# A change to a kernel

A Trainium2 kernel in raw Bass. Each change is traced through the code before it is run; then its result is given, and at the end why.

## The inputs

The reference program's inputs, by name, type and shape:

~~~text
x: float32 [4, 1024, 256]
cond_1024: float32 [4, 256]
ctx_1024: float32 [4, 77, 256]
L0_xcond_w_ada: float32 [256, 2304]
L0_xcond_b_ada: float32 [2304]
L0_xcond_w_qkv: float32 [256, 768]
L0_xcond_b_qkv: float32 [768]
L0_xcond_w_so: float32 [256, 256]
L0_xcond_b_so: float32 [256]
L0_xcond_w_q: float32 [256, 256]
L0_xcond_b_q: float32 [256]
L0_xcond_w_kv: float32 [256, 512]
L0_xcond_b_kv: float32 [512]
L0_xcond_w_co: float32 [256, 256]
L0_xcond_b_co: float32 [256]
L0_xcond_w_m1: float32 [256, 2048]
L0_xcond_b_m1: float32 [2048]
L0_xcond_w_m2: float32 [1024, 256]
L0_xcond_b_m2: float32 [256]
L1_xcond_ln_gamma: float32 [256]
L1_xcond_ln_beta: float32 [256]
L1_xcond_Wq: float32 [256, 256]
L1_xcond_Wk: float32 [256, 256]
L1_xcond_Wv: float32 [256, 256]
L1_xcond_router_W: float32 [768, 3]
L1_xcond_router_b: float32 [3]
L1_xcond_e_w1: float32 [3, 768, 512]
L1_xcond_e_b1: float32 [3, 512]
L1_xcond_e_w2: float32 [3, 512, 256]
L1_xcond_e_b2: float32 [3, 256]
L1_xcond_gate_w1: float32 [768, 256]
L1_xcond_gate_b1: float32 [256]
L1_xcond_gate_w2: float32 [256, 256]
L1_xcond_gate_b2: float32 [256]
L1_xcond_out_w: float32 [256, 256]
L1_xcond_out_b: float32 [256]
~~~

## The kernel

This version passes the check below. Parts that the changes do not touch are left out, as marked.

~~~python
from contextlib import ExitStack
import concourse.bass as bass
from concourse import mybir
F32 = mybir.dt.float32
BF16 = mybir.dt.bfloat16
ALU = mybir.AluOpType
ACT = mybir.ActivationFunctionType
AX = mybir.AxisListType
P = 128
NB, L, C = 4, 1024, 256
CB = C // P
WIN, SHIFT = 128, 64
# ... lines 13 to 16 left out
SLOTS, PAIR, PAR = 4, 2, 2
# ... lines 18 to 23 left out
RH = 2 * C
RB = RH // P
W1N = E * RH + C
# ... lines 27 to 32 left out
BANK_JOBS = [
# ... lines 34 to 37 left out
    ["pv0", "pv1", "h10", "xv0", "xv1"],
    ["ln3", "m1", "m3", "m5", "m7", "h01", "h11", "h21"],
    ["m0", "m2", "m4", "m6", "ln4", "h00", "h20", "hg"],
    ["mo", "ps", "wt", "rt", "e0", "e1", "e2", "g2"],
]
JOB = {name: (bank, i + (len(jobs) if name == "h10" else 0), len(jobs))
# ... lines 44 to 46 left out
for _name, _k in (("ada", 9 * CB), ("qkv", 3 * CB), ("q", CB), ("kv", 2 * CB), ("m1", 2 * HJ), ("gamma", CB),
                  ("beta", CB), ("e_b1", E * RB), ("gate_b1", CB), ("cond", NB * CB), ("e_b2", E * CB)):
# ... lines 49 to 51 left out
FIRST_ORDER = ["h00", "h01", "h10", "h11", "h20", "h21", "hg"]
TANH_ORDER = [f"m{j}" for j in range(HJ)] + FIRST_ORDER
# ... lines 54 to 60 left out
def bass_pixart_experts(nc, x, cond, ctx_in, w_ada, b_ada, w_qkv, b_qkv, w_so, b_so, w_q, b_q, w_kv, b_kv,
# ... lines 62 to 66 left out
    with ExitStack() as stack:
# ... lines 68 to 83 left out
        W2p = sb("W2p", [P, E * RB, C])
# ... lines 85 to 133 left out
        S = prob_or_scores[:, :].rearrange("p (t h c) -> p t h c", t=TILES, h=H)
# ... lines 135 to 146 left out
        hE = gT[:, :, :].rearrange("p (a k) t -> p a k t", a=2)
# ... lines 148 to 150 left out
        wT = sb("wT", [LC, UT])
# ... lines 152 to 178 left out
        full = [sem(f"full{i}") for i in range(8)]
# ... lines 180 to 187 left out
        tanh_done, half_gated, gated = sem("tanh_done"), sem("half_gated"), sem("gated")
# ... lines 189 to 202 left out
        def wait_full(eng, name, u):
            bank, i, n = JOB[name]
            eng.wait_ge(full[bank], u * n + (i + 1))
        def wait_drained(eng, name, u):
            bank, i, n = JOB[name]
            eng.wait_ge(drained[bank], u * n + (i + 2))
        def wait_free(eng, name, u):
            bank, i, n = JOB[name]
            eng.wait_ge(drained[bank], u * n + (i + 1))
# ... lines 212 to 218 left out
        col_loads = [("ada", b_ada, 9 * CB), ("qkv", b_qkv, 3 * CB), ("q", b_q, CB), ("kv", b_kv, 2 * CB), ("m1", b_m1, 2 * HJ),
                     ("gamma", gamma, CB), ("beta", beta, CB), ("e_b1", e_b1.rearrange("e r -> (e r)"), E * RB),
# ... lines 221 to 228 left out
        def part_loads(dst, part):
            k = slice(part * CB, (part + 1) * CB)
            return [(dst[:, :, e * RH:(e + 1) * RH], ew1[e][:, k, :]) for e in range(E)] + \
                   [(dst[:, :, E * RH:W1N], gw1[:, k, :])]
# ... lines 233 to 248 left out
        assert RB // 2 == CB
        block = stack.enter_context(nc.Block())
        @block.sync
        def _(sp):
# ... lines 253 to 284 left out
            sp.dma_start(ew2[:, :, :], e2_rows[:, 0:2 * RB, :]).then_inc(ew2_loaded, 16)
# ... lines 286 to 293 left out
            sp.dma_start(ew2[:, 0:RB, :], e2_rows[:, 2 * RB:3 * RB, :]).then_inc(ew2_loaded, 16)
# ... lines 295 to 319 left out
        def _(pe):
# ... lines 321 to 404 left out
            def fold_turn_second(e):
                pe.wait_ge(ew2_loaded, 16 if e < 2 else 32)
                src = e * RB if e < 2 else 0
                for h in range(CB):
                    bk = fold_bank(f"t{e}{h}")
                    for k in range(RB):
                        m = pe.transpose(bk[:, k * P:(k + 1) * P], ew2[:, src + k, h * P:(h + 1) * P], ident[:, :])
                    m.then_inc(fold_full, 1)
            def fold_second(e):
                pe.wait_ge(fold_read, FOLD_JOBS.index(f"t{e}1") + 1)
                for k2 in range(RB // 2):
# ... lines 416 to 460 left out
            def turn(name, src, u, sem_, per):
# ... lines 462 to 467 left out
                m.then_inc(full[JOB[name][0]], 1)
            def feature_major(name, w, c0, src, u):
# ... lines 470 to 475 left out
                m.then_inc(full[JOB[name][0]], 1)
            def bias_first(name, which):
                i = BIAS.index(which)
                lhsT = ones3 if i >= 3 else chooseB if which == "mo" else chooseA
                pe.matmul(bank_of(name)[:, :], lhsT[:, :], bias3[:, i:i + 1, :].to_broadcast([96, TILES, C]),
                          start=True, stop=False, skip_group_check=True)
            def token_major(name, src, w, nk, last=True):
# ... lines 483 to 487 left out
                m.then_inc(full[JOB[name][0]], 1)
# ... lines 489 to 495 left out
            def a_v(t, u):
# ... lines 497 to 501 left out
                if t == TILES - 1:
                    m.then_inc(full[JOB["v"][0]], 1)
            def a_scores(t, s, u):
# ... lines 505 to 512 left out
                m.then_inc(full[s], 1)
            def a_turn_probs(t, s, u):
# ... lines 515 to 518 left out
                m.then_inc(full[s], 1)
            def a_values(t, s, u):
# ... lines 521 to 528 left out
                if s == SLOTS - 1:
                    m.then_inc(full[4], 1)
            def a_turn_outputs(name, src, pv, u):
                wait_drained(pe, pv, u)
                wait_free(pe, name, u)
                bk = bank_of(name)
                for f in range(CB):
                    for t in range(TILES):
                        m = pe.transpose(bk[:, f * UT + t * P:f * UT + (t + 1) * P], src[:, t, f * P:(f + 1) * P], ident[:, :])
                m.then_inc(full[JOB[name][0]], 1)
            def a_project(turn_name, src, name, w, u):
                wait_free(pe, name, u)
                bias_first(name, name)
                wait_drained(pe, turn_name, u)
                token_major(name, src, w, CB)
            def a_turn_query(u):
                turn("ln2", xnA, u, normed[1], TILES)
            def a_query(u):
                wait_drained(pe, "ln2", u)
                feature_major("q2", Wq2, 0, hA, u)
            def a_cross_scores(t, s, u):
                if t == 0 and s == 0:
                    wait_drained(pe, "q2", u)
                wait_free(pe, f"c{t}{s}", u)
                r = slice(32 * s, 32 * s + 32)
                for j in range(PAIR):
                    m = pe.matmul(psum[s][:, j * PAR * LC:(j + 1) * PAR * LC].rearrange("p (e k) -> p e k", e=PAR),
                                  q2T[r, j, t * P:(t + 1) * P], kc[r, :, j, :], start=True, stop=True)
                m.then_inc(full[s], 1)
            def a_turn_picked(t, s, u):
                if s % 2 == 0:
                    pe.wait_ge(picked, u * (TILES * 2) + (2 * t + s // 2 + 1))
                wait_free(pe, f"y{t}{s}", u)
                for i in range(HPS):
                    m = pe.transpose(psum[s][0:LC, i * P:(i + 1) * P], Dx[:, t, s * HPS + i, :], ident[:, :])
                m.then_inc(full[s], 1)
            def a_cross_values(t, s, u):
                if s == 0:
                    wait_free(pe, f"xv{t}", u)
                wait_drained(pe, f"y{t}{s}", u)
                for i in range(HPS):
                    h = head(s, i)
                    m = pe.matmul(psum[4][:, h * DV:(h + 1) * DV], probT[0:LC, s, i, :], vc[:, h, :], start=True, stop=True)
                if s == SLOTS - 1:
                    m.then_inc(full[4], 1)
            def b_hidden(j, u):
                name = f"m{j}"
                if j == 0:
                    wait_drained(pe, "ln3", u)
                wait_free(pe, name, u)
                for half in range(2):
                    for k in range(CB):
                        c = half * HID + j * P
                        m = pe.matmul(bank_of(name)[:, half * UT:(half + 1) * UT], Wm1[:, k, c:c + P], hB[:, k, :],
                                      start=(k == 0), stop=(k == CB - 1))
                m.then_inc(full[JOB[name][0]], 1)
            def b_down(j, u):
                if j == 0:
                    wait_free(pe, "mo", u)
                    bias_first("mo", "mo")
                wait_drained(pe, f"m{j}", u)
                for t in range(TILES):
                    m = pe.matmul(psum[7][:, t * C:(t + 1) * C], gT[:, j, t * P:(t + 1) * P], Wm2_g[:, j, :],
                                  start=False, stop=(j == HJ - 1), skip_group_check=True)
                if j == HJ - 1:
                    m.then_inc(full[7], 1)
            def b_turn_normed(u):
                turn("ln4", xnB, u, normed[3], TILES)
            def b_proto_scores(u):
                wait_drained(pe, "ln4", u)
                wait_free(pe, "ps", u)
                for t in range(TILES):
                    for k in range(CB):
                        m = pe.matmul(psum[7][:, t * (LC + E):(t + 1) * (LC + E)], nxT[:, k, t * P:(t + 1) * P], GpR[:, k, :],
                                      start=(k == 0), stop=(k == CB - 1))
                m.then_inc(full[7], 1)
            def b_turn_weights(u):
                pe.wait_ge(proto_steps, u * 3 + 3)
                wait_free(pe, "wt", u)
                for t in range(TILES):
# ... lines 609 to 615 stand in the diff
                m.then_inc(full[7], 1)
            def b_first_nx(name, c0, u):
                wait_free(pe, name, u)
                for n in range(2):
                    for k in range(CB):
# ... lines 621 to 626 stand in the diff
                m.then_inc(full[JOB[name][0]], 1)
# ... lines 628 to 645 stand in the diff
                pe.wait_ge(gated, u * len(FIRST_ORDER) + len(FIRST_ORDER))
                token_major("g2", gs, Wg2, CB)
            def first_unit(u):
                pe.wait_ge(init_read, 9)
                a_turn_input(u)
                context_turned(0)
                a_k(u)
                a_q(u)
                context_keys(0)
                a_v(0, u)
                a_v(1, u)
                context_values(0)
                for s in range(SLOTS):
                    a_scores(0, s, u)
                fold_gates(1)
                for s in range(SLOTS):
                    a_turn_probs(0, s, u)
                fold_gates(2)
                for s in range(SLOTS):
                    a_scores(1, s, u)
                fold_gates(3)
                pe.wait_ge(readA, 3)
                for s in range(SLOTS):
                    a_values(0, s, u)
                fold_mlp_gates(0)
                for s in range(SLOTS):
                    a_turn_probs(1, s, u)
                fold_mlp_gates(1)
                for s in range(SLOTS):
                    a_values(1, s, u)
                fold_router()
                a_turn_outputs("o1", on, "pv1", u)
                fold_expert_biases()
                pe.wait_ge(prepared, 1)
                pe.wait_ge(gatedA, 4)
                a_project("o1", oT, "so", Wso_g, u)
                fold_turn_qk()
                fold_qk()
                a_turn_query(u)
                a_query(u)
                for t in range(TILES):
                    for s in range(SLOTS):
                        a_cross_scores(t, s, u)
                fold_anchor()
                fold_turn_second(0)
                for s in range(SLOTS):
                    a_turn_picked(0, s, u)
                fold_second(0)
                for s in range(SLOTS):
                    a_cross_values(0, s, u)
                fold_turn_second(1)
                fold_second(1)
                fold_turn_second(2)
                for s in range(SLOTS):
                    a_turn_picked(1, s, u)
                fold_second(2)
                for s in range(SLOTS):
                    a_cross_values(1, s, u)
                a_turn_input(u + 1)
                a_turn_outputs("o2", on2, "xv1", u)
                a_project("o2", oT2, "co", Wco_g, u)
                pe.wait_ge(wb_loaded, 16 * (len(wb_loads) + len(evidence_loads)))
                pe.wait_ge(prepared_b, 1)
            def both(ua, ub, first=None, last=None):
                a_k(ua)
                if first is not None:
                    for name in ("hg", "h21", "g2"):
                        wait_drained(pe, name, ub - 1)
                    wait_drained(pe, "xv1", ub)
                    alone(pe)
                    prep_b_context(first)
                if last is not None:
                    wait_drained(pe, "xv1", ub)
                    alone(pe)
                    context_turned(last)
                a_q(ua)
                if first is not None:
                    prep_b_evidence(first, 0)
                    prep_b_evidence(first, 1)
                if last is not None:
                    context_keys(last)
                a_v(0, ua)
                if first is not None:
                    prep_b_evidence(first, 2)
                    prep_b_evidence(first, 3)
                if last is not None:
                    context_values(last)
                a_scores(0, 0, ua)
                a_scores(0, 1, ua)
                a_v(1, ua)
                a_scores(0, 2, ua)
                a_scores(0, 3, ua)
                if first is not None:
                    pe.wait_ge(readB, first * 5 + 5)
                if last is not None:
                    pe.wait_ge(readA, last * 3 + 3)
                turn("ln3", xnB, ub, normed[2], TILES)
                a_turn_probs(0, 0, ua)
                b_hidden(0, ub)
                a_turn_probs(0, 1, ua)
                b_hidden(1, ub)
                a_turn_probs(0, 2, ua)
                a_turn_probs(0, 3, ua)
                a_scores(1, 0, ua)
                b_hidden(2, ub)
                a_scores(1, 1, ua)
                if first is not None:
                    pe.wait_ge(gatedB, first * HJ + HJ)
                b_down(0, ub)
                a_scores(1, 2, ua)
                a_scores(1, 3, ua)
                b_down(1, ub)
                b_hidden(3, ub)
                a_values(0, 0, ua)
                a_values(0, 1, ua)
                b_hidden(4, ub)
                a_values(0, 2, ua)
                a_values(0, 3, ua)
                b_down(2, ub)
                a_turn_probs(1, 0, ua)
                a_turn_probs(1, 1, ua)
                b_hidden(5, ub)
                a_turn_probs(1, 2, ua)
# ... lines 769 to 784 stand in the diff
                a_query(ua)
                b_down(7, ub)
                for s in range(SLOTS):
                    a_cross_scores(0, s, ua)
                a_cross_scores(1, 0, ua)
                a_cross_scores(1, 1, ua)
                b_turn_normed(ub)
                a_cross_scores(1, 2, ua)
                a_cross_scores(1, 3, ua)
                b_proto_scores(ub)
# ... lines 795 to 825 stand in the diff
                a_project("o2", oT2, "co", Wco_g, ua)
            prep_weights()
            first_unit(0)
            with pe.Fori(0, NB) as b:
                both(b * UNITS + 1, b * UNITS, first=b)
                with pe.Fori(1, UNITS - 1) as r:
                    u = b * UNITS + r
                    both(u + 1, u)
                both(b * UNITS + UNITS, b * UNITS + (UNITS - 1), last=b + 1)
        @block.scalar
        def _(act):
            def copy_job(dst, name, u, view=None):
                wait_full(act, name, u)
                act.activation(dst, bank_of(name)[:, :] if view is None else view, ACT.Copy).then_inc(drained[JOB[name][0]], 1)
            def modulate(dst, name, u, scale, shift):
                wait_full(act, name, u)
                for f in range(CB):
                    i = act.activation(dst[:, f, :], bank_of(name)[:, f * UT:(f + 1) * UT], ACT.Identity,
                                       bias=shift(f), scale=scale(f))
                i.then_inc(drained[JOB[name][0]], 1)
            def add_bias(dst, name, u, c0):
                wait_full(act, name, u)
                for f in range(CB):
                    i = act.activation(dst[:, f, :], bank_of(name)[:, f * UT:(f + 1) * UT], ACT.Identity,
                                       bias=cols[:, c0 + f:c0 + f + 1])
                i.then_inc(drained[JOB[name][0]], 1)
            def a_modulate(name, u, first):
                modulate(hA, name, u, lambda f: modA[:, first + f:first + f + 1], lambda f: modA[:, first + CB + f:first + CB + f + 1])
            def a_keys(u):
                wait_full(act, "k", u)
                for e, m in enumerate((maskE, maskO)):
                    for f in range(CB):
                        i = act.activation(km[:, e, f, :], bank_of("k")[:, f * UT:(f + 1) * UT], ACT.Identity,
                                           bias=kbias[:, e, f:f + 1], scale=m[:, 0:1])
                i.then_inc(drained[JOB["k"][0]], 1)
            def a_copy_values(u):
                wait_full(act, "v", u)
                act.activation(va[:, :, :, 0:D], bank_of("v")[:, :].rearrange("p (t h d) -> p t h d", t=TILES, h=H), ACT.Copy)\
                   .then_inc(drained[JOB["v"][0]], 1)
            def a_exp(t, s, u):
                wait_drained(act, f"s{t}{s}", u)
                act.activation(prob[:, s], prob[:, s], ACT.Exp, scale=float(D) ** -0.5).then_inc(probs, 1)
            def a_copy_turned(t, s, u, kind, np_=P):
                name = f"{kind}{t}{s}"
                wait_full(act, name, u)
                act.activation(probT[0:np_, s], psum[s][0:np_, :].rearrange("p (i q) -> p i q", i=HPS), ACT.Copy)\
                   .then_inc(drained[s], 1)
            def a_copy_outputs(name, dst, u):
                copy_job(dst[:, :, :].rearrange("p f t -> p (f t)"), name, u)
            def a_copy_scores(t, s, u):
                wait_full(act, f"c{t}{s}", u)
                act.activation(S[:, t, s * HPS:(s + 1) * HPS, :], psum[s][:, 0:HPS * LC].rearrange("p (i c) -> p i c", i=HPS),
                               ACT.Copy).then_inc(drained[s], 1)
            def a_cross_exp(t, half, u):
                act.wait_ge(shifted, u * (TILES * SLOTS) + (2 * (2 * t + half) + 2))
                g = slice(half * (H // 2), (half + 1) * (H // 2))
                act.activation(Dx[:, t, g], Dx[:, t, g], ACT.Exp, scale=float(D) ** -0.5).then_inc(cross_exp, 1)
            def b_tanh_mlp(j, u):
                name = f"m{j}"
                if j == 0:
                    act.wait_ge(mixed, u + 1)
                wait_full(act, name, u)
                act.activation(tb[tb_of(name)][:, 0:UT], bank_of(name)[:, 0:UT], ACT.Tanh, bias=b1half[:, j:j + 1], scale=0.5)
                c = COLS["m1"] + j
                act.activation(gT[:, j, :], bank_of(name)[:, 0:UT], ACT.Identity, bias=cols[:, c:c + 1]).then_inc(tanh_done, 1)
            def b_tanh_first(name, dst, d0, n0, u):
                i = FIRST_ORDER.index(name)
                if i >= 2:
                    act.wait_ge(gated, u * len(FIRST_ORDER) + (i - 1))
                wait_full(act, name, u)
                for n in range(2):
                    act.activation(tb[tb_of(name)][:, n * UT:(n + 1) * UT], bank_of(name)[:, n * UT:(n + 1) * UT], ACT.Tanh,
                                   bias=betaH[:, n0 + n:n0 + n + 1], scale=0.5)
                for n in range(2):
                    o = dst[:, d0 + n, :]
                    if n == 0:
                        act.activation(o, bank_of(name)[:, 0:UT], ACT.Identity, bias=betaF[:, n0:n0 + 1]).then_inc(tanh_done, 1)
                    else:
                        act.activation(o, bank_of(name)[:, UT:2 * UT], ACT.Identity, bias=betaF[:, n0 + 1:n0 + 2])\
                           .then_inc(drained[JOB[name][0]], 1)
# ... lines 906 to 910 left out
            def b_proto_exp(u):
                wait_drained(act, "ps", u)
                act.activation(pw[:, :, :], pw[:, :, :], ACT.Exp, scale=float(C) ** -0.5).then_inc(proto_exp, 1)
            def b_copy_weights(u):
                wait_full(act, "wt", u)
                act.activation(wT[:, :], bank_of("wt")[0:LC, 0:UT], ACT.Copy).then_inc(drained[JOB["wt"][0]], 1)
            def b_route_exp(u):
                act.wait_ge(route_steps, u * 5 + 2)
                act.activation(rl[:, :, :], rl[:, :, :], ACT.Exp).then_inc(route_exp, 1)
            def b_gate_tanh(u):
                wait_full(act, "g2", u)
                act.activation(tg[:, :], psum[7][:, :], ACT.Tanh, scale=0.5).then_inc(drained[7], 1)
            def stage_a(u):
                a_modulate("ln1", u, 0)
                a_keys(u)
                a_copy_values(u)
                for s in range(SLOTS):
                    a_exp(0, s, u)
                for s in range(SLOTS):
                    a_copy_turned(0, s, u, "p")
                for s in range(SLOTS):
                    a_exp(1, s, u)
                for s in range(SLOTS):
                    a_copy_turned(1, s, u, "p")
                a_copy_outputs("o1", oT, u)
                a_modulate("ln2", u, 2 * CB)
                add_bias(q2T, "q2", u, COLS["q"])
                for t in range(TILES):
                    for s in range(SLOTS):
                        a_copy_scores(t, s, u)
                for t in range(TILES):
                    a_cross_exp(t, 0, u)
                    a_cross_exp(t, 1, u)
                    for s in range(SLOTS):
                        a_copy_turned(t, s, u, "y", LC)
                a_copy_outputs("o2", oT2, u)
            def both(ua, ub, first=None, last=None):
                if last is not None:
                    act.wait_ge(doneA, last + 1)
                a_modulate("ln1", ua, 0)
                a_keys(ua)
                a_copy_values(ua)
                a_exp(0, 0, ua)
                if first is not None:
                    act.wait_ge(doneB, first + 1)
                b_modulate(ub)
                a_exp(0, 1, ua)
                a_copy_turned(0, 0, ua, "p")
                a_exp(0, 2, ua)
                b_tanh_mlp(0, ub)
                a_exp(0, 3, ua)
                a_copy_turned(0, 1, ua, "p")
                b_tanh_mlp(1, ub)
                a_copy_turned(0, 2, ua, "p")
                a_copy_turned(0, 3, ua, "p")
                b_tanh_mlp(2, ub)
                for s in range(SLOTS):
                    a_exp(1, s, ua)
                b_tanh_mlp(3, ub)
                b_tanh_mlp(4, ub)
                a_copy_turned(1, 0, ua, "p")
                a_copy_turned(1, 1, ua, "p")
                b_tanh_mlp(5, ub)
                a_copy_turned(1, 2, ua, "p")
                a_copy_turned(1, 3, ua, "p")
                a_copy_outputs("o1", oT, ua)
                b_tanh_mlp(6, ub)
                b_tanh_mlp(7, ub)
                a_modulate("ln2", ua, 2 * CB)
                add_bias(q2T, "q2", ua, COLS["q"])
                for s in range(SLOTS):
                    a_copy_scores(0, s, ua)
                a_copy_scores(1, 0, ua)
                a_copy_scores(1, 1, ua)
                b_affine(ub)
                a_copy_scores(1, 2, ua)
                a_copy_scores(1, 3, ua)
                b_proto_exp(ub)
# ... lines 989 to 998 stand in the diff
                b_tanh_first("h20", hE[:, 0], 0, 8, ub)
                a_cross_exp(1, 0, ua)
                b_tanh_first("h21", hE[:, 0], 2, 10, ub)
                a_cross_exp(1, 1, ua)
                b_tanh_first("hg", gs, 0, 12, ub)
                for s in range(SLOTS):
                    a_copy_turned(1, s, ua, "y", LC)
                a_copy_outputs("o2", oT2, ua)
                b_gate_tanh(ub)
            act.wait_ge(init_read, 1)
            act.activation(tanhT[:, :, :], cols[:, COLS["cond"]:COLS["cond"] + NB * CB].rearrange("p (b k) -> p k b", k=CB),
                           ACT.Tanh, scale=0.5).then_inc(init_tanh, 1)
            act.wait_ge(doneA, 1)
            stage_a(0)
            act.wait_ge(prepared_b, 1)
            with act.Fori(0, NB) as b:
                both(b * UNITS + 1, b * UNITS, first=b)
                with act.Fori(1, UNITS - 1) as r:
                    u = b * UNITS + r
                    both(u + 1, u)
                both(b * UNITS + UNITS, b * UNITS + (UNITS - 1), last=b + 1)
        @block.gpsimd
        def _(pool):
            def rstd_of(i, eps, u):
                pool.wait_ge(stats[i], u * 4 + 4)
                alone(pool)
                pool.tensor_scalar(vare[i][:, :], mv[i][:, :, 1], eps, None, ALU.add).then_inc(rstds[i], 1)
                pool.wait_ge(rstds[i], u * 2 + 1)
                pool.tensor_tensor(rstd[i][:, :], vare[i][:, :], neghalf[:, :], ALU.pow).then_inc(rstds[i], 1)
            def a_shift(t, s, u):
                pool.wait_ge(topk, u * TOPK_PER_UNIT + (topk_base(t, s) + HPS))
                g = slice(s * HPS, (s + 1) * HPS)
                pool.tensor_tensor(Dx[:, t, g, :], S[:, t, g, :], M1[:, t, g, 0:1].to_broadcast([P, HPS, LC]), ALU.subtract)\
                    .then_inc(shifted, 1)
            def gate_a(b):
                for n, (dst, w) in enumerate(((Wso_g, Wso), (Wco_g, Wco))):
                    for k in range(CB):
                        pool.tensor_tensor(dst[:, k, :], w[:, k, :], Gall[:, bass.ds((b & 3) * 3 + n, 1), :]
                                           .rearrange("p a c -> p (a c)"), ALU.mult).then_inc(gatedA, 1)
            def gate_b(b):
                pool.wait_ge(wm2_loaded, b * 16 + 16)
                for k in range(HJ):
                    pool.tensor_tensor(Wm2_g[:, k, :], Wm2_g[:, k, :], Gall[:, bass.ds((b & 3) * 3 + 2, 1), :]
                                       .rearrange("p a c -> p (a c)"), ALU.mult).then_inc(gatedB, 1)
            def cross(u):
                for t in range(TILES):
                    for s in range(SLOTS):
                        a_shift(t, s, u)
                        if (t, s) == (1, 1):
                            rstd_of(0, EPS0, u + 1)
            def stage_a(u):
                rstd_of(0, EPS0, u)
                rstd_of(1, EPS0, u)
                cross(u)
            def both(ua, ub, first=None, last=None):
                rstd_of(2, EPS0, ub)
                if first is not None:
                    gate_b(first)
                if last is not None:
                    wait_full(pool, "co", ub)
                    alone(pool)
                    gate_a(last)
                rstd_of(1, EPS0, ua)
                rstd_of(3, EPS1, ub)
                cross(ua)
            pool.memset(ident[:, :], 0.0).then_inc(consts, 1)
            pool.memset(maskE[:, :], 0.0).then_inc(consts, 1)
            pool.memset(maskO[:, :], 0.0).then_inc(consts, 1)
            pool.memset(neghalf[:, :], -0.5).then_inc(consts, 1)
            pool.memset(ones3[:, :], 1.0).then_inc(consts, 1)
            pool.memset(va[:, :, :, :], 1.0).then_inc(consts, 1)
            pool.memset(vc[:, :, :], 1.0).then_inc(consts, 1)
            pool.memset(bias3[:, :, :], 0.0).then_inc(consts, 1)
            pool.wait_ge(consts, 8)
            pool.affine_select(out=ident[:, :], in_=ident[:, :], compare_op=ALU.not_equal, fill=1.0, base=0,
                               pattern=[[-1, P]], channel_multiplier=1).then_inc(consts, 1)
            pool.wait_ge(consts, 9)
            pool.wait_ge(init_read, 9)
# ... lines 1077 to 1086 left out
        def _(dve):
# ... lines 1088 to 1097 left out
            def three_parts(np_, r0, r1):
                n = r1 - r0
                cur = rows[0:np_, r0:r1, :]
                part, rest = split_b[0:np_, 0:n, :], split[0:np_, 0:n, :]
                for p in range(3):
                    chain(dve.tensor_copy(part, cur))
                    chain(dve.tensor_copy(bias3[32 * p:32 * p + np_, r0:r1, :], part))
                    if p < 2:
                        chain(dve.tensor_tensor(rest, cur, part, ALU.subtract))
# ... lines 1107 to 1190 left out
            def fold_second(e):
                for k2 in range(RB // 2):
                    k = e * RB + 2 * k2
# ... lines 1194 to 1282 left out
            def a_topk(t, s, u, steps=(0, 1, 2, 3)):
                if 0 in steps:
                    wait_drained(dve, f"c{t}{s}", u)
                base = u * TOPK_PER_UNIT + topk_base(t, s)
                if 0 in steps:
                    alone(dve)
                def phase(n, one):
                    if n not in steps:
                        return
                    for i in range(HPS):
                        if n and i % 2 == 0:
                            dve.wait_ge(topk, base + ((n - 1) * HPS + i + 2))
                            alone(dve)
                        one(s * HPS + i).then_inc(topk, 1)
                phase(0, lambda h: dve.max(M1[:, t, h, :], S[:, t, h, :]))
                phase(1, lambda h: dve.match_replace(K[:, h, :], M1[:, t, h, :], S[:, t, h, :], KNOCKED))
                phase(2, lambda h: dve.max(M2[:, h, :], K[:, h, :]))
                phase(3, lambda h: dve.match_replace(K[:, h, :], M2[:, h, :], K[:, h, :], KNOCKED))
# ... lines 1301 to 1315 left out
            def b_silu(name, dst, d0, u):
                wait_drained(dve, name, u)
                o = dst[:, d0:d0 + 2, :].rearrange("p k t -> p (k t)")
                dve.scalar_tensor_tensor(o, tb[tb_of(name)][:, :], 1.0, o, ALU.add, ALU.mult).then_inc(gated, 1)
# ... lines 1320 to 1381 left out
            def first_unit(u):
# ... lines 1383 to 1399 left out
                for count in (full[4], drained[4]):
# ... lines 1401 to 1410 left out
                for s in range(SLOTS):
                    a_topk(0, s, u)
                a_pick(0, 0, u)
                a_topk(1, 0, u)
                a_pick(0, 1, u)
                fold_anchor()
                fold_turn_second(0)
                a_topk(1, 1, u)
                fold_second(0)
                a_norm_input(u + 1)
                a_topk(1, 2, u)
                wait_full(dve, "ln2", u)
                ln_apply(0, xin, xnA, u + 1)
                a_topk(1, 3, u)
                a_pick(1, 0, u)
                a_pick(1, 1, u)
                a_normalise(2, "xv0", on2, 0, u)
                fold_turn_second(1)
                fold_second(1)
                fold_turn_second(2)
                fold_second(2)
                a_normalise(3, "xv1", on2, 1, u)
                prepared_for_b()
                a_residual(x2, x1, "co", u)
                wait_drained(dve, "co", u)
            def both(ua, ub, first=None, last=None):
                if last is not None:
                    wait_drained(dve, "ln2", ub)
                    alone(dve)
                    prep_a(last)
                ln_stats(2, x2, ub)
                a_bias_queries(ua)
                if first is not None:
                    prep_b(first)
                    prep_b_context(first)
                if last is not None:
                    context_turned(last)
                ln_apply(2, x2, xnB, ub)
                if first is not None:
                    prep_b_evidence(first, 0)
                    prep_b_evidence(first, 1)
                if last is not None:
                    context_keys(last)
                if first is not None:
                    prep_b_evidence(first, 2)
                    prep_b_evidence(first, 3)
                if last is not None:
                    context_values(last)
                a_softmax(0, range(SLOTS), ua)
                b_swiglu(0, ub)
                b_swiglu(1, ub)
                a_softmax(1, (0, 1), ua)
                b_swiglu(2, ub)
                a_softmax(1, (2, 3), ua)
                b_swiglu(3, ub)
                b_swiglu(4, ub)
                a_normalise(0, "pv0", on, 0, ua)
                b_swiglu(5, ub)
                a_normalise(1, "pv1", on, 1, ua)
                a_residual(x1, xin, "so", ua)
                wait_drained(dve, "so", ua)
                ln_stats(1, x1, ua)
                b_swiglu(6, ub)
                ln_apply(1, x1, xnA, ua)
                b_swiglu(7, ub)
                a_residual(x2, x2, "mo", ub)
                wait_drained(dve, "mo", ub)
                ln_stats(3, x2, ub)
                a_topk(0, 0, ua, (0, 1))
                ln_apply(3, x2, xnB, ub)
                a_topk(0, 0, ua, (2, 3))
                a_topk(0, 1, ua, (0, 1))
                b_proto_shift(ub)
                a_topk(0, 1, ua, (2, 3))
                b_proto_norm(ub)
                a_topk(0, 2, ua)
                b_route_shift(ub)
                a_topk(0, 3, ua, (0, 1))
# ... lines 1489 to 1498 stand in the diff
                a_norm_input(ua + 1)
                b_silu("h11", hE[:, 1], 2, ub)
                a_topk(1, 2, ua)
                wait_full(dve, "ln2", ua)
                ln_apply(0, xin, xnA, ua + 1)
                a_topk(1, 3, ua)
                b_silu("h20", hE[:, 0], 0, ub)
                a_pick(1, 0, ua)
                a_pick(1, 1, ua)
                a_normalise(2, "xv0", on2, 0, ua)
                b_mix(1, ub)
                b_silu("h21", hE[:, 0], 2, ub)
                b_silu("hg", gs, 0, ub)
                b_mix(2, ub)
                a_normalise(3, "xv1", on2, 1, ua)
                b_finish(ub)
                dve.wait_ge(y_ready, ub + 1)
                a_residual(x2, x1, "co", ua)
                wait_drained(dve, "co", ua)
                alone(dve)
            prep_weights()
            first_unit(0)
            with dve.Fori(0, NB) as b:
                both(b * UNITS + 1, b * UNITS, first=b)
                with dve.Fori(1, UNITS - 1) as r:
                    u = b * UNITS + r
                    both(u + 1, u)
                both(b * UNITS + UNITS, b * UNITS + (UNITS - 1), last=b + 1)
_INS = ["x", "cond_1024", "ctx_1024"] + \
       ["L0_xcond_" + n for n in ("w_ada", "b_ada", "w_qkv", "b_qkv", "w_so", "b_so", "w_q", "b_q", "w_kv", "b_kv", "w_co", "b_co",
                                  "w_m1", "b_m1", "w_m2", "b_m2")] + \
       ["L1_xcond_" + n for n in ("ln_gamma", "ln_beta", "Wq", "Wk", "Wv", "router_W", "router_b", "e_w1", "e_b1", "e_w2", "e_b2",
                                  "gate_w1", "gate_b1", "gate_w2", "gate_b2", "out_w", "out_b")]
_OUT = (NB, L, C)
def kernel(**inputs):
    import numpy as _np
    import concourse.bacc as _bacc
    from concourse import mybir as _mybir
    from concourse.bass_utils import run_bass_kernel_spmd as _run
    nc = _bacc.Bacc("TRN2", target_bir_lowering=False, num_devices=1)
    arrays, args = {}, []
    for name in _INS:
        a = _np.ascontiguousarray(inputs[name])
        arrays[f"in_{name}_dram"] = a
        args.append(nc.dram_tensor(f"in_{name}_dram", a.shape, _mybir.dt.from_np(a.dtype), kind="ExternalInput").ap())
    args.append(nc.dram_tensor("out_dram", _OUT, _mybir.dt.float32, kind="ExternalOutput").ap())
    bass_pixart_experts(nc, *args)
    r = _run(nc, [arrays], core_ids=[0])
    return r.results[0]["out_dram"]
~~~

## The check

Each version is built for the chip and then run in the instruction-level simulator with its race detector on. The run must end, and the outputs must be finite and agree with the reference within bounds. A version can fail by a data race, a semaphore race, a deadlock, NaN or inf, wrong values, a read of memory that it has not written, or a refusal by the build. The simulator fills memory that was never written with NaN and refuses most reads of bytes that still belong to an earlier tile.

## Change 1, to the kernel above

~~~diff
--- before.py
+++ after.py
@@ -609,7 +609,6 @@
                     m = pe.transpose(bank_of("wt")[0:LC, t * P:(t + 1) * P], pw[:, t, :], ident[:, :])
                 m.then_inc(full[JOB["wt"][0]], 1)
             def b_router(u):
-                wait_drained(pe, "wt", u)
                 wait_free(pe, "rt", u)
                 for t in range(TILES):
                     m = pe.matmul(psum[7][:, t * E:(t + 1) * E], wT[:, t * P:(t + 1) * P], Vp[:, W1N:W1N + E], start=True, stop=True)
@@ -621,6 +620,8 @@
                         pe.matmul(bank_of(name)[:, n * UT:(n + 1) * UT], W1nx[:, k, c0 + n * P:c0 + (n + 1) * P], nxT[:, k, :],
                                   start=(n == 0 and k == 0), stop=False, skip_group_check=True)
             def b_first_evidence(name, c0, u):
+                if name == FIRST_ORDER[0]:
+                    wait_drained(pe, "wt", u)
                 for n in range(2):
                     m = pe.matmul(bank_of(name)[:, n * UT:(n + 1) * UT], Vp[:, c0 + n * P:c0 + (n + 1) * P], wT[:, :],
                                   start=False, stop=True, skip_group_check=True)
@@ -628,18 +629,19 @@
             def b_first(name, c0, u):
                 b_first_nx(name, c0, u)
                 b_first_evidence(name, c0, u)
-            def b_second(e, part, u):
+            def b_second(e, blocks_, u):
                 name = f"e{e}"
-                if part == 0:
-                    wait_free(pe, name, u)
-                    bias_first(name, name)
-                pe.wait_ge(gated, u * len(FIRST_ORDER) + (2 * e + part + 1))
-                for k in (2 * part, 2 * part + 1):
+                for k in blocks_:
+                    if k == 0:
+                        wait_free(pe, name, u)
+                        bias_first(name, name)
+                    if k % 2 == 0:
+                        pe.wait_ge(gated, u * len(FIRST_ORDER) + (2 * e + k // 2 + 1))
                     for t in range(TILES):
                         m = pe.matmul(psum[7][:, t * C:(t + 1) * C], hE[:, e % 2, k, t * P:(t + 1) * P], W2p[:, e * RB + k, :],
                                       start=False, stop=(k == RB - 1), skip_group_check=True)
-                if part == 1:
-                    m.then_inc(full[7], 1)
+                    if k == RB - 1:
+                        m.then_inc(full[7], 1)
             def b_gate(u):
                 wait_free(pe, "g2", u)
                 bias_first("g2", "g2")
@@ -769,16 +771,16 @@
                 a_turn_probs(1, 3, ua)
                 a_values(1, 0, ua)
                 a_values(1, 1, ua)
+                b_down(3, ub)
                 a_values(1, 2, ua)
                 a_values(1, 3, ua)
-                b_down(3, ub)
+                b_down(4, ub)
                 a_turn_outputs("o1", on, "pv1", ua)
-                b_down(4, ub)
+                b_down(5, ub)
                 if last is not None:
                     pe.wait_ge(gatedA, last * 4 + 4)
                 a_project("o1", oT, "so", Wso_g, ua)
                 b_hidden(6, ub)
-                b_down(5, ub)
                 b_hidden(7, ub)
                 a_turn_query(ua)
                 b_down(6, ub)
@@ -795,31 +797,33 @@
                 b_first_nx("h00", 0, ub)
                 b_first_nx("h01", 2 * P, ub)
                 b_turn_weights(ub)
-                b_first_nx("h10", RH, ub)
+                b_first_evidence("h00", 0, ub)
                 b_router(ub)
-                b_first_evidence("h00", 0, ub)
                 b_first_evidence("h01", 2 * P, ub)
-                b_first_evidence("h10", RH, ub)
-                b_second(0, 0, ub)
-                b_second(0, 1, ub)
+                b_first("h10", RH, ub)
+                b_second(0, (0, 1), ub)
                 b_first("h11", RH + 2 * P, ub)
+                b_second(0, (2, 3), ub)
                 for s in range(SLOTS):
                     a_turn_picked(0, s, ua)
                 b_first("h20", 2 * RH, ub)
                 a_cross_values(0, 0, ua)
                 a_cross_values(0, 1, ua)
-                b_second(1, 0, ub)
+                b_second(1, (0, 1), ub)
                 a_cross_values(0, 2, ua)
                 a_cross_values(0, 3, ua)
-                b_second(1, 1, ub)
+                b_second(1, (2, 3), ub)
                 b_first("h21", 2 * RH + 2 * P, ub)
                 b_first("hg", 3 * RH, ub)
                 for s in range(SLOTS):
                     a_turn_picked(1, s, ua)
-                b_second(2, 0, ub)
-                for s in range(SLOTS):
-                    a_cross_values(1, s, ua)
-                b_second(2, 1, ub)
+                b_second(2, (0, 1), ub)
+                a_cross_values(1, 0, ua)
+                a_cross_values(1, 1, ua)
+                b_second(2, (2,), ub)
+                a_cross_values(1, 2, ua)
+                a_cross_values(1, 3, ua)
+                b_second(2, (3,), ub)
                 a_turn_input(ua + 1)
                 a_turn_outputs("o2", on2, "xv1", ua)
                 b_gate(ub)
@@ -989,10 +993,10 @@
                 b_copy_weights(ub)
                 b_tanh_first("h00", hE[:, 0], 0, 0, ub)
                 b_route_exp(ub)
+                b_tanh_first("h01", hE[:, 0], 2, 2, ub)
                 a_cross_exp(0, 0, ua)
-                b_tanh_first("h01", hE[:, 0], 2, 2, ub)
+                b_tanh_first("h10", hE[:, 1], 0, 4, ub)
                 a_cross_exp(0, 1, ua)
-                b_tanh_first("h10", hE[:, 1], 0, 4, ub)
                 b_tanh_first("h11", hE[:, 1], 2, 6, ub)
                 for s in range(SLOTS):
                     a_copy_turned(0, s, ua, "y", LC)
@@ -1489,10 +1493,10 @@
                 b_route_norm(ub)
                 a_topk(0, 3, ua, (2, 3))
                 b_silu("h00", hE[:, 0], 0, ub)
+                b_silu("h01", hE[:, 0], 2, ub)
                 a_pick(0, 0, ua)
-                b_silu("h01", hE[:, 0], 2, ub)
+                a_topk(1, 0, ua)
                 a_pick(0, 1, ua)
-                a_topk(1, 0, ua)
                 a_topk(1, 1, ua)
                 b_silu("h10", hE[:, 1], 0, ub)
                 b_mix(0, ub)
~~~

### Trace

1. The diff in order.
   - `b_router`: loses `wait_drained(pe, "wt", u)`. Touches `drained[7]`, `wT`.
   - `b_first_evidence`: for `h00` only, gains that same wait.
   - `b_second`: takes a tuple of blocks. Touches bank 7, `gated`, `full[7]`, `hE`, `W2p`.
   - PE `both`, middle: `b_down(3)`, `b_down(4)` and `b_down(5)` each move earlier. Touches `gT`, bank 7.
   - PE `both`, tail: `h00` evidence goes before the router, all of `h10` after it. `b_second(0, ...)` is split around `h11`, and `b_second(2, ...)` around the cross values.
   - ACT `both`: `h01` goes before `a_cross_exp(0, 0)`, `h10` before `a_cross_exp(0, 1)`.
   - DVE `both`: `b_silu("h01")` goes before `a_pick(0, 0)`, `a_topk(1, 0)` before `a_pick(0, 1)`.

2. Does the router read `wT` too early? Bank 7 has jobs mo, ps, wt, rt, e0, e1, e2, g2, so wt has i=2, rt i=3, n=8. `wait_drained("wt")` asks for `drained[7] >= 8u+4`. `wait_free("rt")` asks for `8u+3+1 = 8u+4`. The values are equal: 4 at u=0, 12 at u=1. The remaining wait in `b_router` covers the `wT` read.

3. Does the evidence matmul now have its wait? Its first caller in `both` is `b_first_evidence("h00", 0, ub)`, and `FIRST_ORDER[0]` is `"h00"`. It waits for `8u+4`, which `b_copy_weights` raises on finishing `wT`. The `h01` and `h10` evidence follow on the same queue. The next write of `wT` waits for the next wt full count, incremented by a later PE transpose. Matmuls complete in program order by the Trainium skill's TensorE page, so the old reads are over.

4. Open accumulation groups. `h00` is open in bank 6 and `h01` in bank 5 while wt goes to bank 7. The clear of a `start=True` matmul stays within its bank (the Trainium skill, PSUM page). `h10` opens bank 4 only after `wait_free`: i=2+5=7, n=5, hence `drained[4] >= 5ub+8 = 5ua+3`, the drain of pv1 of ua. xv0 then asks for `5ua+4`, the drain of `h10` by ACT. No other group in banks 4, 5 or 6 starts in between.

5. `b_second` by hand, with RB=4 since `RB // 2 == CB` and CB=2. (0,1) with e=0: at k=0 it waits for `drained[7] >= 8u+5` (rt drained), writes the bias, waits `gated >= 7u+1`; k=1 adds no wait. (2,3): k=2 waits `7u+2`, k=3 increments `full[7]`. For e=1 the gates are 7u+3 and 7u+4. For e=2: (0,1) waits 7u+5, (2,) waits 7u+6 and increments nothing, (3,) needs no fresh wait as the silu producing blocks 2 and 3 was already met, and increments once. That is one increment per expert, in order rt, e0, e1, e2, g2. `stop` remains k==3.

6. Can the `e0` group open across `h11` be damaged? `h11` uses bank 5 and the picked transposes use banks 0 to 3, after `e0` closed. For `e2`, the cross values write `psum[4]`. Bank 7 is untouched by any other job until k=3. The partial sum survives.

7. Is `hE[:, 0]` overwritten early? ACT writes blocks 0 and 1 for `h20` after `full` of `h20`. PE issues `b_first("h20")` after both parts of expert 0, so those reads are complete. `h21` is later still. In the next unit, `b_tanh_mlp(0)` waits for `mixed` and for `full` of m0, both beyond the last block of expert 2. `tb`: `h10` waits `gated >= 7u+1`, `h11` waits 7u+2, each protecting the buffer two jobs back; the tanh order is unchanged.

8. The `b_down` moves. `b_down(3)` waits for the drain of m3; DVE does `b_swiglu(3)` before `a_normalise(0)`, and ACT does tanh 3 before `a_copy_turned(1, 0)`. `b_down(4)` likewise depends on no later PE work. `b_down(5)` sits after `a_turn_outputs("o1")`, which waits for pv1 drained; DVE does `b_swiglu(5)` before pv1, so that wait is already implied. Hidden 5 is issued well before. The order 3, 4, 5, 6, 7 holds, and j=7 still signals `full[7]`. `gatedA` on the last unit is waited for just before `a_project`, as needed for `Wso_g`.

9. Is there a cycle in the tail? PE: wt, ev h00, router, ev h01, h10, e0 first half, h11, e0 second half, y0. ACT: copy wt, h00, route_exp, h01, cross_exp(0,0), h10, cross_exp(0,1), h11, copies. DVE: route_shift, topk(0,3) steps 0 and 1, route_norm, topk(0,3) steps 2 and 3, silu h00, silu h01, pick(0,0), topk(1,0), pick(0,1), topk(1,1), silu h10, mix 0.
   - ACT h00 needs wt drained, which ACT raised. Route_exp needs DVE's route_shift, which needs the router; PE reaches it without ACT beyond wt.
   - DVE silu h01 needs ACT h01, whose input needs only PE evidence. ACT h10 needs silu h00. ACT h11 needs silu h01, and PE h11 needs `h01` drained. No edge points forward.
   - `a_cross_exp(0, 1)` needs the Pool shifts of slots 2 and 3, fed by topk(0,2) and (0,3), earlier on DVE. topk(1,0) needs c10 drained, earlier on ACT.
   - Then y0 needs the picks, e1 needs mix 0, mix 0 needs e0 full. PE gives e0 before y0.

10. The end of the unit. e2 (0,1) needs mix 1 and silu h20. Mix 1 follows `a_normalise(2, "xv0")`, whose cross values PE issued before. xv1 needs xv0 drained, and y1 drained by ACT after hg; hg needs gated 7u+5, silu h20. Block 2 needs silu h21, after mix 1. Mix 2 needs e2 full, and DVE normalises xv1 after mix 2; PE does not wait for xv1 drained until `a_turn_outputs("o2")`, past k=3. All advance.

11. Does `a_topk(1, 0)` destroy what `a_pick(0, 1)` reads? Its writes are `K[:, h, :]` and `M2[:, h, :]`, without t, for h in slot 0. By the `a_cross_exp` halves and `picked` per two slots, pick(0,1) concerns slots 2 and 3, and pick(0,0), which owns slot 0, comes before. The body of `a_pick` is left out. `first_unit` calls pick(0,0), topk(1,0), pick(0,1) in precisely this sequence with the same `topk_base` counts, so a count depending on the order could not have fitted both callers. `a_topk(1, 1)` touches slot 1, which of the two t=0 picks only pick(0,0) reads.

12. Ranking: no fault was found. The riskiest new access is the `wT` read by the `h00` evidence ahead of the router, closed by `wait_drained(pe, "wt", u)` under `name == FIRST_ORDER[0]`; second is slot 0 of `K`, closed by `a_pick(0, 0, ua)` standing before `a_topk(1, 0, ua)` and by the `topk` waits inside the latter. The left-out `a_pick` body leaves a small doubt. The version is expected to pass.

Verdict before the run: it passes the check (chance of passing: 93 in 100).

### Result

The version passed the check.

## Why change 1 passed

A near version failed with a data race:

~~~text
RaceCondition: Single-core race (core 0)
WRITE(wT) without proper synchronization with prior op READ(wT) which is PE instruction #569, but this WRITE is only synchronized with PE instructions through #567.
Prior Instruction I-1244 :  PE Matmult out=[dt.float32@bank6_set+256:[[512, 128], [1, 256]]] in=[dt.float32@wT_set:[[256, 77], [1, 256]], dt.float32@Vp_set+128:[[1795, 77], [1, 128]]] start_tensor_calc=False stop_tensor_calc=True tile_size=(128, 128) tile_position=(0, 0)  update:S[full6]++1
[cut]
~~~

From that version to this one:

~~~diff
--- before.py
+++ after.py
@@ -610,5 +610,4 @@
                 m.then_inc(full[JOB["wt"][0]], 1)
             def b_router(u):
-                wait_drained(pe, "wt", u)
                 wait_free(pe, "rt", u)
                 for t in range(TILES):
@@ -622,4 +621,6 @@
                                   start=(n == 0 and k == 0), stop=False, skip_group_check=True)
             def b_first_evidence(name, c0, u):
+                if name == FIRST_ORDER[0]:
+                    wait_drained(pe, "wt", u)
                 for n in range(2):
                     m = pe.matmul(bank_of(name)[:, n * UT:(n + 1) * UT], Vp[:, c0 + n * P:c0 + (n + 1) * P], wT[:, :],
~~~

The change puts `b_first_evidence("h00", 0, ub)` ahead of `b_router(ub)`, so the evidence matmul becomes the first PE reader of `wT` after the weights are turned. ACT writes `wT` in `b_copy_weights`, which waits only for the full count of `wt`. The opposite direction, that PE reads after that write, needs PE's own wait. In this version it is `wait_drained(pe, "wt", u)` under `if name == FIRST_ORDER[0]:`, that is `drained[7] >= 8u+4`. Everything later on the PE queue inherits it. `b_router` loses nothing either: `wait_free(pe, "rt", u)` asks for the same 8u+4.

The near version kept the wait in `b_router`, behind the moved evidence. The message names I-1244, PE #569, a matmul reading `wT` and `Vp_set+128`, writing `bank6_set+256` and incrementing `full6`: the second half of `h00` evidence. The write of `wT` is ordered only after PE through #567, likely the `wt` transpose that signals `full[7]`. The read was issued with nothing making it follow the write, so the two race.

In the kernel before the change, `b_router` stood ahead of all the evidence, and its wait protected them. The rule comes from the message and the code: a cross-engine read needs a wait that covers its producer before the first reader in queue order.

The trace in hindsight. The forecast was right. Step 3 decided it, with step 2's recount showing both waits at 8u+4; the near version's race is on the access that step 12 ranked riskiest.

Step 11 is false in "Its writes are `K[:, h, :]` and `M2[:, h, :]`": phase 0 also writes `M1[:, t, h, :]`, which carries t and so leaves the t=0 values alone. The same step guessed at the left-out `a_pick` body, namely which slots each pick reads. Steps 9 and 10 assumed that the left-out `b_mix` drains the expert jobs of bank 7. The pass settles these doubts for the simulator's check of this order only; no chip run is shown.

To carry over. When a consumer is moved ahead of the instruction that carried a shared wait, check that the wait now stands before the first reader in the engine's new queue order.
